# Reordered ending of the main-loop schedule, with last-batch position counts sharing the gate bank and the first tile's row scatter split in two

A Trainium2 kernel in raw Bass, reviewed for correctness before it was run.

## The reference

~~~python
import numpy as np
import jax
import jax.numpy as jnp
def _softmax(x, axis=-1):
    return jax.nn.softmax(x, axis=axis)
def _gelu(x):
    return jax.nn.gelu(x, approximate=True)
def _silu(x):
    return jax.nn.silu(x)
def _sigmoid(x):
    return jax.nn.sigmoid(x)
def _layernorm(x, axis=-1, eps=1e-05):
    m = jnp.mean(x, axis=axis, keepdims=True)
    v = jnp.var(x, axis=axis, keepdims=True)
    return (x - m) / jnp.sqrt(v + eps)
def _scatter_add(tgt, idx, src, axis=0):
    return tgt.at[idx].add(src)
def _segment_sum(src, seg, n):
    return jax.ops.segment_sum(src, seg, n)
kernel_name = 'mk_flamingo_gated_d2_seqx_r4_5016f5'
def setup_inputs(seed: int=0):
    np.random.seed(seed)
    _w = jnp.asarray
    def _rec_inputs():
        import jax
        import jax.numpy as jnp
        _rk = jax.random.key(seed)
        x = 7.22e-05 + 1 * jax.random.normal(jax.random.fold_in(_rk, 1), (8, 256, 512), jnp.float32)
        _lenS = 256 - jax.random.randint(jax.random.fold_in(_rk, 7), (8,), 0, max(1, 256 // 4) + 1, jnp.int32)
        _lenS2 = 256 - jax.random.randint(jax.random.fold_in(_rk, 8), (8,), 0, max(1, 256 // 4) + 1, jnp.int32)
        _ctx_2048P = jax.random.normal(jax.random.fold_in(_rk, 11), (8, 16, 512), jnp.float32)
        _ctx_2048c = jax.random.dirichlet(jax.random.fold_in(_rk, 511), 0.3 * jnp.ones((16,), jnp.float32), (8, 256))
        _ctx_2048t = jnp.einsum('bsk,bkd->bsd', _ctx_2048c, _ctx_2048P)
        _ctx_2048t = _ctx_2048t * jax.lax.rsqrt(jnp.mean(jnp.square(_ctx_2048t)) + 1e-12) * 0.953939
        ctx_2048 = 4.13588e-05 + 0.999923 * (_ctx_2048t + 0.3 * jax.random.normal(jax.random.fold_in(_rk, 611), (8, 256, 512), jnp.float32))
        _g = jax.random.normal(jax.random.fold_in(_rk, 9001), (2, 2), jnp.float32)
        _g = jnp.sign(_g) * jnp.maximum(jnp.abs(_g), 1.0) + (_g == 0) * 1.0
        g_xattn = _g[0]
        g_ffn = _g[1]
        return (x, ctx_2048, g_xattn, g_ffn)
    x, ctx_2048, g_xattn, g_ffn = _rec_inputs()
    def _L0_xattn_setup():
        import jax, jax.numpy as jnp
        import numpy as np
        B, S, DIM, HD = (4, 256, 512, 128)
        H = DIM // HD
        GN_EPS = 0.001
        def _decay_masks(n_heads, seq_len):
            gam = 1.0 - 2.0 ** (-5.0 - jnp.arange(n_heads, dtype=jnp.float32))
            idx = jnp.arange(seq_len, dtype=jnp.float32)
            expo = idx[None, :] - idx[:, None]
            D = jnp.where(expo[None, :, :] <= 0, gam[:, None, None] ** expo[None, :, :], 0.0)
            return D / jnp.sqrt(D.sum(axis=-1))[:, None, :]
        key = jax.random.key(seed)
        ks = jax.random.split(key, 8)
        x = jax.random.normal(ks[0], (B, S, DIM), dtype=jnp.float32)
        k = jax.random.normal(ks[1], (B, S, DIM), dtype=jnp.float32)
        v = jax.random.normal(ks[2], (B, S, DIM), dtype=jnp.float32)
        Wh = jax.random.normal(ks[3], (H, HD, HD), dtype=jnp.float32) / np.sqrt(HD)
        wg_w = jax.random.normal(ks[4], (DIM, DIM), dtype=jnp.float32) / np.sqrt(DIM)
        wo_w = jax.random.normal(ks[5], (DIM, DIM), dtype=jnp.float32) / np.sqrt(DIM)
        gn_gamma = jnp.ones((DIM,), dtype=jnp.float32)
        gn_beta = jnp.zeros((DIM,), dtype=jnp.float32)
        return {'x': x, 'k': k, 'v': v, 'Wh': Wh, 'wg_w': wg_w, 'wo_w': wo_w, 'gn_gamma': gn_gamma, 'gn_beta': gn_beta}
    _L0_xattn_all = _L0_xattn_setup()
    _L0_xattn_in = {k: v for k, v in _L0_xattn_all.items() if k in ('Wh', 'wg_w', 'wo_w', 'gn_gamma', 'gn_beta')}
    del _L0_xattn_all
    def _L0_ffn_setup():
        import jax, jax.numpy as jnp
        import numpy as np
        DIM = 512
        N_EXPERTS = 8
        TOP_K = 2
        key = jax.random.key(seed)
        ks = jax.random.split(key, 5)
        x = jax.random.normal(ks[0], (4, 1024, DIM), dtype=jnp.float32)
        W_up = jax.random.normal(ks[1], (DIM, DIM), dtype=jnp.float32) * (1.0 / np.sqrt(DIM))
        W_down = jax.random.normal(ks[2], (DIM, DIM), dtype=jnp.float32) * (1.0 / np.sqrt(DIM))
        W_gate = jax.random.normal(ks[3], (N_EXPERTS, DIM), dtype=jnp.float32) * (1.0 / np.sqrt(DIM))
        W_expert = jax.random.normal(ks[4], (DIM, DIM), dtype=jnp.float32) * (1.0 / np.sqrt(DIM))
        return {'x': x, 'W_up': W_up, 'W_down': W_down, 'W_gate': W_gate, 'W_expert': W_expert}
    _L0_ffn_all = _L0_ffn_setup()
    _L0_ffn_in = {k: v for k, v in _L0_ffn_all.items() if k in ('W_up', 'W_down', 'W_gate', 'W_expert')}
    del _L0_ffn_all
    def _L1_xattn_setup():
        import jax, jax.numpy as jnp
        import numpy as np
        N_HEAD = 8
        key = jax.random.key(seed)
        k1, k2, k3 = jax.random.split(key, 3)
        b, d, m = (4, 256, 512)
        c, n = (256, 512)
        q = jax.random.normal(k1, (b, d, m), dtype=jnp.float32)
        k = jax.random.normal(k2, (d // d * b, d, n), dtype=jnp.float32).reshape(b, d, n)
        v = jax.random.normal(k3, (b, c, n), dtype=jnp.float32)
        return {'q': q, 'k': k, 'v': v}
    _L1_xattn_all = _L1_xattn_setup()
    _L1_xattn_in = {k: v for k, v in _L1_xattn_all.items() if k in ()}
    del _L1_xattn_all
    def _L1_ffn_setup():
        import jax, jax.numpy as jnp
        import numpy as np
        TOPK = 6
        CAP = 256
        ROUTE_SCALE = 1.0
        key = jax.random.key(seed)
        k = jax.random.split(key, 6)
        B, T, C = (2, 512, 512)
        E, H, HS = (64, 64, 128)
        std = 0.01
        return {'x': jax.random.normal(k[0], (B, T, C), jnp.float32), 'w_gate': jax.random.normal(k[1], (C, E), jnp.float32) * std, 'w_shared_up': jax.random.normal(k[2], (C, 2 * HS), jnp.float32) * std, 'w_shared_down': jax.random.normal(k[3], (HS, C), jnp.float32) * std, 'w_up': jax.random.normal(k[4], (E, C, 2 * H), jnp.float32) * std, 'w_down': jax.random.normal(k[5], (E, H, C), jnp.float32) * std}
    _L1_ffn_all = _L1_ffn_setup()
    _L1_ffn_in = {k: v for k, v in _L1_ffn_all.items() if k in ('w_gate', 'w_shared_up', 'w_shared_down', 'w_up', 'w_down')}
    del _L1_ffn_all
    return {'x': x, 'ctx_2048': ctx_2048, 'g_xattn': g_xattn, 'g_ffn': g_ffn, 'L0_xattn_Wh': _L0_xattn_in['Wh'], 'L0_xattn_wg_w': _L0_xattn_in['wg_w'], 'L0_xattn_wo_w': _L0_xattn_in['wo_w'], 'L0_xattn_gn_gamma': _L0_xattn_in['gn_gamma'], 'L0_xattn_gn_beta': _L0_xattn_in['gn_beta'], 'L0_ffn_W_up': _L0_ffn_in['W_up'], 'L0_ffn_W_down': _L0_ffn_in['W_down'], 'L0_ffn_W_gate': _L0_ffn_in['W_gate'], 'L0_ffn_W_expert': _L0_ffn_in['W_expert'], 'L1_ffn_w_gate': _L1_ffn_in['w_gate'], 'L1_ffn_w_shared_up': _L1_ffn_in['w_shared_up'], 'L1_ffn_w_shared_down': _L1_ffn_in['w_shared_down'], 'L1_ffn_w_up': _L1_ffn_in['w_up'], 'L1_ffn_w_down': _L1_ffn_in['w_down']}
def reference(x, ctx_2048, g_xattn, g_ffn, L0_xattn_Wh, L0_xattn_wg_w, L0_xattn_wo_w, L0_xattn_gn_gamma, L0_xattn_gn_beta, L0_ffn_W_up, L0_ffn_W_down, L0_ffn_W_gate, L0_ffn_W_expert, L1_ffn_w_gate, L1_ffn_w_shared_up, L1_ffn_w_shared_down, L1_ffn_w_up, L1_ffn_w_down):
    import jax
    import jax.numpy as jnp
    def _L0_xattn_ref(x, k, v, Wh, wg_w, wo_w, gn_gamma, gn_beta):
        import jax, jax.numpy as jnp
        import numpy as np
        B, S, DIM, HD = (4, 256, 512, 128)
        H = DIM // HD
        GN_EPS = 0.001
        def _decay_masks(n_heads, seq_len):
            gam = 1.0 - 2.0 ** (-5.0 - jnp.arange(n_heads, dtype=jnp.float32))
            idx = jnp.arange(seq_len, dtype=jnp.float32)
            expo = idx[None, :] - idx[:, None]
            D = jnp.where(expo[None, :, :] <= 0, gam[:, None, None] ** expo[None, :, :], 0.0)
            return D / jnp.sqrt(D.sum(axis=-1))[:, None, :]
        b, s, dim = x.shape
        h, hd, _ = Wh.shape
        xh = x.reshape(b, s, h, hd)
        kh = k.reshape(b, s, h, hd)
        vh = v.reshape(b, s, h, hd)
        Q = jnp.einsum('bshd,hde->bshe', xh, Wh)
        K = jnp.einsum('bshd,hde->bshe', kh, Wh)
        V = jnp.einsum('bshd,hde->bshe', vh, Wh)
        scores = jnp.einsum('bshe,bthe->bhst', Q, K) / jnp.sqrt(jnp.float32(hd))
        Dn = _decay_masks(h, s)
        masked = scores * Dn[None, :, :, :]
        A = jnp.maximum(jnp.abs(masked.sum(axis=0)), 1.0)
        O = jnp.einsum('hst,bthe->bshe', A, V).reshape(b, s, dim)
        mu = O.mean(axis=-1, keepdims=True)
        var = O.var(axis=-1, keepdims=True)
        Y = (O - mu) / jnp.sqrt(var + GN_EPS) * gn_gamma + gn_beta
        W = jax.nn.relu(x @ wg_w)
        return W * Y @ wo_w
    def _L0_ffn_ref(x, W_up, W_down, W_gate, W_expert):
        import jax, jax.numpy as jnp
        import numpy as np
        DIM = 512
        N_EXPERTS = 8
        TOP_K = 2
        logits = jnp.einsum('bsd,ed->bse', x, W_gate)
        routing_weights, selected_experts = jax.lax.top_k(logits, TOP_K)
        shared_out = jnp.einsum('bsd,od->bso', jax.nn.relu(jnp.einsum('bsd,od->bso', x, W_up)), W_down)
        rw = jax.nn.softmax(routing_weights, axis=-1)
        expert_out = jnp.einsum('bsd,do->bso', x, W_expert)
        moe_out = jnp.sum(rw, axis=-1, keepdims=True) * expert_out
        return shared_out + moe_out
    def _L1_xattn_ref(q, k, v):
        import jax, jax.numpy as jnp
        import numpy as np
        N_HEAD = 8
        b, d, m = q.shape
        c = v.shape[1]
        h = N_HEAD
        qh = q.reshape(b * h, d // h, m)
        kh = k.reshape(b * h, d // h, -1)
        vh = v.reshape(b * h, c // h, -1)
        scale = 1.0 / jnp.sqrt(jnp.asarray(d // h, dtype=q.dtype))
        qk = jnp.einsum('bdm,bdn->bmn', qh, kh) * scale
        sm = jax.nn.softmax(qk, axis=-1)
        ret = jnp.einsum('bmn,bcn->bcm', sm, vh)
        return ret.reshape(b, c, m)
    def _L1_ffn_ref(x, w_gate, w_shared_up, w_shared_down, w_up, w_down):
        import jax, jax.numpy as jnp
        import numpy as np
        TOPK = 6
        CAP = 256
        ROUTE_SCALE = 1.0
        B, T, C = x.shape
        E = w_gate.shape[1]
        x_flat = x.reshape(-1, C)
        N = x_flat.shape[0]
        su = x_flat @ w_shared_up
        y_s, g_s = jnp.split(su, 2, axis=-1)
        shared = jax.nn.silu(g_s) * y_s @ w_shared_down
        scores = jax.nn.sigmoid(x_flat @ w_gate)
        _, topk_idx = jax.lax.top_k(scores, TOPK)
        w = jnp.take_along_axis(scores, topk_idx, axis=-1)
        w = w / w.sum(-1, keepdims=True) * ROUTE_SCALE
        flat_e = topk_idx.reshape(-1)
        oh = jax.nn.one_hot(flat_e, E, dtype=jnp.int32)
        pos = jnp.take_along_axis(jnp.cumsum(oh, axis=0), flat_e[:, None], axis=1)[:, 0] - 1
        valid = pos < CAP
        pos_c = jnp.where(valid, pos, CAP - 1)
        token_ids = jnp.repeat(jnp.arange(N), TOPK)
        x_disp = jnp.zeros((E, CAP, C), x.dtype).at[flat_e, pos].set(x_flat[token_ids], mode='drop')
        up = jnp.einsum('ecd,edh->ech', x_disp, w_up)
        g_r, v_r = jnp.split(up, 2, axis=-1)
        h_r = jax.nn.silu(g_r) * v_r
        out_r = jnp.einsum('ech,ehd->ecd', h_r, w_down)
        y_ts = out_r[flat_e, pos_c]
        y_ts = jnp.where(valid[:, None], y_ts, 0.0)
        routed = (y_ts.reshape(N, TOPK, C) * w[:, :, None]).sum(axis=1)
        return (shared + routed).reshape(B, T, C)
    x = x + jnp.tanh(g_xattn[0]) * _L0_xattn_ref(_layernorm(x, axis=-1), ctx_2048, ctx_2048, L0_xattn_Wh, L0_xattn_wg_w, L0_xattn_wo_w, L0_xattn_gn_gamma, L0_xattn_gn_beta)
    x = x + jnp.tanh(g_ffn[0]) * _L0_ffn_ref(_layernorm(x, axis=-1), L0_ffn_W_up, L0_ffn_W_down, L0_ffn_W_gate, L0_ffn_W_expert)
    x = x + jnp.tanh(g_xattn[1]) * _L1_xattn_ref(_layernorm(x, axis=-1), ctx_2048, ctx_2048)
    x = x + jnp.tanh(g_ffn[1]) * _L1_ffn_ref(_layernorm(x, axis=-1), L1_ffn_w_gate, L1_ffn_w_shared_up, L1_ffn_w_shared_down, L1_ffn_w_up, L1_ffn_w_down)
    return x
_drawn_inputs = setup_inputs
def setup_inputs(seed=0):
    import zlib
    import numpy as np
    out = dict(_drawn_inputs(seed))
    spreads = {'g_ffn': (-1.0, 0.6), 'L0_xattn_gn_gamma': (1.0, 0.2), 'L0_xattn_gn_beta': (0.0, 0.1)}
    factors = {'L0_ffn_W_gate': 8.0,
     'L1_ffn_w_gate': 8.0,
     'L1_ffn_w_shared_up': 8.0,
     'L1_ffn_w_shared_down': 8.0,
     'L1_ffn_w_up': 8.0,
     'L1_ffn_w_down': 8.0}
    for name, (base, spread) in spreads.items():
        noise = np.random.default_rng([zlib.crc32(name.encode()), seed]).standard_normal(out[name].shape)
        drawn = base * np.exp(spread * noise) if base else spread * noise
        out[name] = jnp.asarray(drawn.astype(out[name].dtype))
    for name, factor in factors.items():
        out[name] = (out[name] * factor).astype(out[name].dtype)
    return out
~~~

## The kernel before

This version passed the check below.

Parts that the change does not touch are left out, as marked.

~~~python
from contextlib import ExitStack
import numpy as np
import concourse.bass as bass
from concourse import mybir
F32 = mybir.dt.float32
BF16 = mybir.dt.bfloat16
U32 = mybir.dt.uint32
ALU = mybir.AluOpType
ACT = mybir.ActivationFunctionType
AX = mybir.AxisListType
P = 128
NB, S, D = 8, 256, 512
T = S // P
NT = NB * T
KC = D // P
H0 = 4
HS = 8
HD = S // HS
G = 4
NG = HS // G
E0 = 8
E1, HE, TOPK, CAP = 64, 64, 6, 256
HT = CAP // P
HC = 2 * HT
SH = 128
GN_EPS, LN_EPS = 1e-3, 1e-5
SCALE1 = float(1.0 / np.sqrt(np.float32(HD)))
ROWS_END = 1 << 15
NOWHERE = 1 << 20
PAIRS = E1 // 2
TAG = 8
XW = D + 2 * TAG
EX = E0 + D
MIX = D // 2 - E0
# ... lines 35 to 42 left out
def build(nc, io, out):
    dram = lambda name, shape, dt=F32: nc.dram_tensor(name, shape, dt, kind="Internal").ap()
# ... lines 45 to 50 left out
    with ExitStack() as outer:
        def sem(name):
            return outer.enter_context(nc.semaphore(name))
        def sb(name, shape, dt=F32, ctx=outer):
            return ctx.enter_context(nc.sbuf_tensor(name, shape, dt))
# ... lines 56 to 66 left out
        with ExitStack() as mid:
# ... lines 68 to 77 left out
            AT = sb("AT", [P, T, H0, S], ctx=mid)
# ... lines 79 to 89 left out
            banks = mid.enter_context(nc.psum_tensor("banks", [P, 2 * KC, D], F32))
# ... lines 91 to 131 left out
def setup_and_scores(nc, io, outer, mid, v):
# ... lines 133 to 135 left out
    sem = lambda n: outer.enter_context(nc.semaphore(n))
    sb = lambda n, s, d=F32: mid.enter_context(nc.sbuf_tensor(n, s, d))
# ... lines 138 to 169 left out
    def sync(sp):
# ... lines 171 to 188 left out
        load_x(1, 1)
        sp.dma_start(gates[:, :], io["gates"]).then_inc(gates_in, 16)
        load_ctx(1, 1)
        weights("gate_in", "wg", "gamma", "beta")
# ... lines 193 to 230 left out
    def scalar(act):
# ... lines 232 to 234 left out
        A = nc.scalar.activation
# ... lines 236 to 247 left out
        act.wait_ge(gates_in, 16)
        A(tg_x[:, :], gates[:, 0:2], ACT.Tanh).then_inc(tg_done, 1)
        A(tg_f[:, :], gates[:, 2:4], ACT.Tanh).then_inc(tg_done, 1)
        with act.Fori(0, NB // 2 - 1) as i:
            for u in range(2):
# ... lines 253 to 260 left out
    def vector(dve):
# ... lines 262 to 267 left out
        PER = 3
        with dve.Fori(0, NB // 2) as i:
            for u in range(2):
# ... lines 271 to 278 left out
                link(last, chain, base)
                nc.vector.tensor_scalar(veps[:, :], mv[:, :, 1], LN_EPS, None, ALU.add).then_inc(var_ok, 1)
                dve.wait_ge(xT_mm, at(i, u))
                dve.wait_ge(rstd_ok, at(i, u))
# ... lines 283 to 297 left out
        for j, part in enumerate(computed):
            dve.wait_ge(sc_chain, 2 + j)
            nc.vector.scalar_tensor_tensor(out=part(mask), in0=part(AT), scalar=-1.0, in1=part(AT), op0=ALU.mult, op1=ALU.max).then_inc(at_done, 1)
        for j, part in enumerate(computed):
            dve.wait_ge(at_done, 1 + j)
            nc.vector.tensor_scalar(part(AT), part(mask), 1.0, None, ALU.max).then_inc(at_done, 1)
        dve.wait_ge(at_done, 4)
    def tensor(pe):
# ... lines 306 to 356 left out
        queries(last_pair, 1)
        values(last_pair, 1)
        pe.wait_ge(q_ok, at(last_pair, 1))
        scores(last_pair, 1)
        for k in range(3):
            last = mm(pS[k][:, :], zeros[:, 0:P], zeros[:, :], start=False, stop=True, skip_group_check=True)
        last.then_inc(s_mm, 1)
    return dict(sync=sync, gpsimd=gpsimd, scalar=scalar, vector=vector, tensor=tensor)
ORDER = [(u.split("+")[0], int(u.split("+")[1])) for u in """
F.out0+0 T.S0+1 T.sum1a+2 T.sum1b+2 F.stats+0 T.V4+2 F.norm+0 T.V5+2 T.V6+2 T.Q7+2 F.out1+0 T.S1+1 T.sum1c+2 F.gateA+0 T.add0+2 F.turnA+0 F.turnB+0
R.x0+3 T.S2+1 T.V7+2 T.Z1+2 T.A1+2 R.acc+2 T.add1+2 T.cT+1 F.next+0 F.gateB+0 T.S3+1 T.P0+1 R.stats+2 F.x1a+0 R.keep+2 T.S4+1 T.M0+1 F.x1b+0 T.Q0+1
R.turnA+2 R.norm+2 F.stats2+0 R.turnB+2 F.norm2+0 T.Q1+1 T.V0+1 F.turn2A+0 F.turn2B+0 R.gates+2 T.S5+1 R.top+2 F.best+0 F.mix+0 R.x1+3 T.S6+1 F.upA+0
T.S7+1 F.upB+0 T.Q2+1 F.weight+0 T.P1+1 F.expert0+0 F.expert1+0 R.slots+2 T.sum0a+1 R.x2+3 T.M1+1 R.weigh+2 T.Q3+1 F.down0+0 F.keys+0 R.pos+2 R.x3+3
T.Q4+1 F.down1+0 T.Q5+1 T.sum0b+1 T.sum0c+1 T.V1+1 T.V2+1 F.stats3+0 T.Z0+1 T.V3+1 F.norm3+0 T.A0+1 T.Q6+1
""".split()]
STEPS = 7
ENDING = [(u.split("/")[0], int(u.split("/")[1])) for u in """
F.out0/7 R.x0/4 T.S0/6 F.out1/7 T.sum1a/5 F.stats/7 T.add0/5 T.S1/6 F.norm/7 F.gateA/7 T.Q7/5 T.cT/6 T.sum1b/5 F.turnA/7 T.V4/5 T.sum1c/5 T.V5/5
T.S2/6 F.turnB/7 F.gateB/7 T.S3/6 T.P0/6 T.Z1/5 T.V6/5 R.x1/4 T.V7/5 T.S4/6 T.add1/5 T.A1/5 T.M0/6 R.stats/5 F.x1a/7 T.Q0/6 F.x1b/7 T.Q1/6 R.norm/5
F.stats2/7 T.V0/6 R.turnA/5 R.turnB/5 T.V1/6 F.norm2/7 T.S5/6 F.turn2A/7 F.turn2B/7 R.gates/5 T.S6/6 F.keys/7 F.mix/7 R.top/5 F.best/7 T.S7/6 T.P1/6
F.upA/7 T.Q2/6 F.weight/7 F.upB/7 F.expert0/7 T.Q3/6 T.M1/6 R.x2/4 R.weigh/5 F.expert1/7 T.sum0a/6 R.pos/5 T.V2/6 T.sum0b/6 T.Q4/6 R.keep/5 R.slots/5
F.down0/7 T.sum0c/6 T.Q5/6 F.down1/7 T.Q6/6 T.V3/6 T.Z0/6 T.Q7/6 R.x0/5 F.stats3/7 L.load/7 F.norm3/7 T.A0/6 R.x1/5 T.V4/6 T.V5/6 L.S0/7 T.add0/6
L.S1/7 L.S2/7 L.S3/7 R.acc/6 L.S4/7 L.P0/7 T.sum1a/6 L.S5/7 T.V6/6 L.M0/7 T.sum1b/6 T.sum1c/6 R.x3/4 T.A1/6 T.add1/6 T.Z1/6 T.V7/6 L.S6/7 L.up0/7
L.Q0/7 R.stats/6 T.cT/7 R.turnA/6 R.turnB/6 R.norm/6 L.S7/7 R.gates/6 L.Q1/7 L.V0/7 R.x2/5 R.pos/6 L.Q2/7 L.M1/7 R.x3/5 R.x0/6 L.V1/7 L.Q3/7 R.keep/6
L.P1/7 L.V2/7 L.Q4/7 L.V3/7 R.top/6 L.Q5/7 L.V4/7 R.weigh/6 L.Q6/7 L.V5/7 L.Q7/7 L.turn0/7 R.x1/6 L.V6/7 R.slots/6 L.V7/7 L.A0/7 L.add0/7 L.gates0/7
L.up1/7 L.stats0/7 R.x2/6 R.x3/6 L.add1/7 L.pos0/7 L.norm0/7 L.A1/7 L.top0/7 L.up2/7 L.stats1/7 F.next/7 L.slots0/7 L.rows0/7 L.turn1/7 R.acc/5
L.norm1/7 L.top1/7 L.gates1/7 L.pos1/7 L.up3/7 L.slots1/7 L.weigh1/7 L.rows1/7 L.weigh0/7
""".split()]
NW = 3
NP = 4
LB = NB - 1
LATE = (3, 4, 5, 6)
UPS = tuple(c for c in range(NB) if c not in LATE)
RELEASES = {
    "F.out0": ("n_ok", 2, 1), "F.out1": ("n_ok", 2, 2), "F.turnA": ("yT_ok", 2, 1), "F.turnB": ("yT_ok", 2, 2),
    "F.gateA": ("zT_ok", 2, 1), "F.gateB": ("zT_ok", 2, 2), "F.x1a": ("x1_ok", 2, 1), "F.x1b": ("x1_ok", 2, 2),
    "F.turn2A": ("x2T_ok", 2, 1), "F.turn2B": ("x2T_ok", 2, 2), "F.mix": ("mix_ok", 2, 2),
    "F.upA": ("uT_ok", 2, 1), "F.upB": ("uT_ok", 2, 2), "F.expert0": ("e_ok", 2, 1), "F.expert1": ("e_ok", 2, 2),
    "F.down0": ("x2_ok", 2, 1), "F.down1": ("x2_ok", 2, 2),
    "T.M0": ("mrow_ok", 2, 1), "T.M1": ("mrow_ok", 2, 2), "T.Z0": ("sums_ok", 2, 1), "T.Z1": ("sums_ok", 2, 2),
    "R.turnA": ("x4T_ok", 2, 1), "R.turnB": ("x4T_ok", 2, 2), "R.gates": ("mark_ok", 1, 1), "R.pos": ("route_ok", 1, 1),
    "L.M0": ("mrow_ok", 2, 1), "L.M1": ("mrow_ok", 2, 2), "L.V0": ("sums_ok", 2, 1), "L.V4": ("sums_ok", 2, 2),
    "L.turn0": ("x4T_ok", 2, 1), "L.turn1": ("x4T_ok", 2, 2), "L.gates0": ("mark_ok", 1, 1), "L.gates1": ("mark_ok", 1, 2),
    "L.pos0": ("route_ok", 1, 1), "L.pos1": ("route_ok", 1, 2),
} | {f"L.up{c}": ("raw_ok", 0, c + 1) for c in range(len(UPS))}
QUADS = {f"{p}.{u}{n}": (s, n + 1) for u, s in (("S", "mx_ok"), ("Q", "exp_ok")) for n in range(8) for p in "TL"}
def schedule():
    units = [(name, s - lag) for s in range(STEPS) for name, lag in ORDER if 0 <= s - lag < NB]
    units[units.index(("F.gateA", 0))] = ("G.gateA", 0)
    units[units.index(("F.gateB", 0))] = ("G.gateB", 0)
    units.insert(units.index(("F.out1", 0)) + 1, ("G.second", 0))
    early = {("F.x1b", 0): (("G.out0", 1), ("G.out1", 1)), ("F.weight", 0): (("F.stats", 1), ("F.norm", 1)),
             ("F.norm3", 0): (("F.turnA", 1), ("F.turnB", 1), ("F.gateA", 1))}
    moved = [(f"F.{n}", 1) for n in ("out0", "out1", "stats", "norm", "turnA", "turnB", "gateA")]
    units = [u for unit in units if unit not in moved for u in (unit, *early.get(unit, ()))]
    return [("G.first", 0)] + units + ENDING
SCHEDULE = schedule()
def occupants():
    placed, order = {}, []
    for name, b in SCHEDULE:
        if name in RELEASES:
            before = None
            if len(order) >= NW:
                old, c = order[-NW]
                s, per, k = RELEASES[old]
                before = (s, per * c + k)
            placed[name, b] = (len(order) % NW, before)
            order.append((name, b))
    return placed
def quad_holders():
    held, waits = ("n_ok", 4), {}
    for name, b in SCHEDULE:
        if name in QUADS:
            waits[name, b] = held
            s, k = QUADS[name]
            held = (s, 8 * b + k)
    return waits
WORK = occupants()
QUAD = quad_holders()
# ... lines 436 to 442 left out
def main_loop(nc, io, outer, mid, v):
    sem = lambda n: outer.enter_context(nc.semaphore(n))
    sb = lambda n, s, d=F32: mid.enter_context(nc.sbuf_tensor(n, s, d))
# ... lines 446 to 502 left out
    pV = banks[:, G + NW, :]
    def bank(name, b):
        return work[WORK[name, b][0]]
    def out_bank(t, b):
        return quad[:, t, :] if b == 1 else bank(f"F.out{t}", b)
    halves = lambda t: t[:, :].rearrange("p (k s) -> p k s", k=2)
    W = {}
# ... lines 510 to 536 left out
    def sync(sp):
# ... lines 538 to 552 left out
        def r_acc(b):
            if b == NB - 2:
                first_pairs()
            sp.wait_ge(W["x3_ok"], 2 * b + 2)
            sp.dma_start(acc_d[b * T:(b + 1) * T, :, :].rearrange("t p d -> p t d"), acc[b % 2][:, :, :]).then_inc(W[f"accst{b % 2}"], 16)
        def r_keep(b):
            sp.wait_ge(W["x4T_ok"], 2 * b + 2)
            sp.dma_start(nrT_d[b, :, :].rearrange("p (k s) -> p k s", k=KC), normRT[:, :, :]).then_inc(W["nr_kept"], 16)
        def shared_rows(b):
# ... lines 562 to 567 left out
    def gpsimd(pool):
# ... lines 569 to 590 left out
        def sum_up(g, n):
            s = KC * g + n
            def stage(b):
# ... lines 594 to 597 left out
                if n == 1:
                    since(pool, W["z_mm"], 2 * b + g)
                    first = probs[(s - 1) % NP]
                    if g == 1 and b < LB:
                        pool.wait_ge(W["q_ok"], 2 * b + 4)
                else:
                    pool.wait_ge(W["sum_ok"], 3 * (2 * b + g) + n - 1)
                    first = psum0
                for q in range(G):
                    ins = g_.tensor_tensor(psum0[:, q, :], first[:, q, :], probs[s % NP][:, q, :], ALU.add)
                ins.then_inc(W["sum_ok"], 1)
            return stage
        def add(g):
            def stage(b):
                pool.wait_ge(W["att_ok"], 2 * b + g + 1)
                since(pool, W[f"accst{b % 2}"], 16 * (b // 2))
                g_.tensor_tensor(acc[b % 2][:, g, :], xs[b % 2][:, g, :], att[:, :], ALU.add).then_inc(W["x3_ok"], 1)
            return stage
        def send_row(b, t, k):
            g_.indirect_dma_start(out=xs_d, out_offset=bass.IndirectOffsetOnAxis(ap=xaddr[b % 2][:, t, k:k + 1], axis=0),
                                  in_=normR[b % 2][:, t, :], in_offset=None, bounds_check=E1 * CAP - 1,
                                  oob_is_err=False).then_inc(W[f"xscat{b % 2}"], 16)
        def send_rows(n):
            def stage(b):
                if n == 0:
                    pool.wait_ge(W["route_ok"], b + 1)
                    if b == 0:
                        pool.wait_ge(W["xs_zero"], 16 * PAIRS)
                per = T * TOPK // 4
                for j in range(n * per, (n + 1) * per):
                    send_row(b, j // TOPK, j % TOPK)
            return stage
        def last_rows(t):
            def stage(b):
                pool.wait_ge(W["route_ok"], last(b, t))
                for k in range(TOPK):
                    send_row(b, t, k)
            return stage
        steps({"R.stats": r_rsqrt, "F.stats": f_rsqrt(1), "F.stats2": f_rsqrt(2), "F.stats3": f_rsqrt(3),
               "T.add0": add(0), "T.add1": add(1), "T.sum0a": sum_up(0, 1), "T.sum0b": sum_up(0, 2), "T.sum0c": sum_up(0, 3),
               "T.sum1a": sum_up(1, 1), "T.sum1b": sum_up(1, 2), "T.sum1c": sum_up(1, 3),
               "R.x0": send_rows(0), "R.x1": send_rows(1), "R.x2": send_rows(2), "R.x3": send_rows(3),
               "L.add0": add(0), "L.add1": add(1), "L.stats0": last_rsqrt(0), "L.stats1": last_rsqrt(1),
               "L.rows0": last_rows(0), "L.rows1": last_rows(1)})
    def scalar(act):
        A = nc.scalar.activation
        act.wait_ge(consts_ok, 5)
        def f_affine(half):
            def stage(b):
                if b == 0:
                    act.wait_ge(v["gate_in"], 16 * 3)
                act.wait_ge(W["nT_mm"], 2 * b + half + 1)
                p = halves(bank(f"F.turn{'AB'[half]}", b))
                for j in range(2):
                    k = 2 * half + j
                    done = A(hT[:, k, :], p[:, j, :], ACT.Identity, bias=beta[:, k:k + 1], scale=gamma[:, k:k + 1])
                done.then_inc(W["yT_ok"], 1)
            return stage
        def f_turn2(half):
            def stage(b):
                act.wait_ge(W["x2T_mm"], 2 * b + half + 1)
                A(normT[:, 2 * half:2 * half + 2, :], halves(bank(f"F.turn2{'AB'[half]}", b)), ACT.Copy).then_inc(W["x2T_ok"], 1)
            return stage
        def f_best(b):
            act.wait_ge(W["gap_ok"], b + 1)
            p = halves(bank("F.mix", b))
            for t in range(T):
                done = A(p[:, t, 0:1], m8[:, t, 0:1], ACT.Exp, bias=m8[:, t, 1:2], scale=-1.0)
            done.then_inc(W["egap_ok"], 1)
        def f_up(half):
            def stage(b):
                act.wait_ge(W["up_mm"], 2 * b + half + 1)
                A(hT[:, 2 * half:2 * half + 2, :], halves(bank(f"F.up{'AB'[half]}", b)), ACT.Relu).then_inc(W["uT_ok"], 1)
            return stage
        def rows_of(g):
            def stage(b):
                act.wait_ge(W["mT_mm"], 2 * b + g + 1)
                A(mrow[g][:, :], bank(f"{'TL'[b == LB]}.M{g}", b)[:, :].bitcast(BF16)[:, 0:D], ACT.Copy).then_inc(W["mrow_ok"], 1)
            return stage
        def exps(s):
# ... lines 678 to 702 left out
        def r_turn(half):
            def stage(b):
                act.wait_ge(W["x4T_mm"], 2 * b + half + 1)
                since(act, W["nr_kept"], 16 * b)
                A(normRT[:, 2 * half:2 * half + 2, :], halves(bank(f"R.turn{'AB'[half]}", b)), ACT.Copy).then_inc(W["x4T_ok"], 1)
            return stage
        def r_exps(part):
            def stage(b):
                each, ts, n = tiles(b, part)
                act.wait_ge(W["top_ok"], n)
                A(etop[:, ts, :], top[:, ts, :], ACT.Exp, scale=-1.0).then_inc(W["etop_ok"], 1)
                act.wait_ge(W["etop_ok"], 2 * n - 1)
                A(etop[:, ts, :], etop[:, ts, :], ACT.Identity, bias=ones32[:, 0:1]).then_inc(W["etop_ok"], 1)
            return stage
        def last_turn(t):
            def stage(b):
                act.wait_ge(W["x4T_mm"], 2 * b + t + 1)
                act.wait_ge(W["nr_kept"], 16 * b)
                A(normRT[:, :, t * P:(t + 1) * P], bank(f"L.turn{t}", b)[:, :].rearrange("p (k s) -> p k s", k=KC), ACT.Copy).then_inc(W["x4T_ok"], 1)
            return stage
        def clear(rows, p, done):
# ... lines 724 to 747 left out
        def shared_raw(c):
            def stage(b):
                act.wait_ge(W["su_mm"], c + 1)
                A(raw[c], bank(f"L.up{c}", b)[:, :], ACT.Copy).then_inc(W["raw_ok"], 1)
            return stage
        for c in range(len(UPS)):
# ... lines 754 to 756 left out
    def vector(dve):
        V = nc.vector
# ... lines 759 to 766 left out
        def moments(stream, st, mv, veps, ok):
            for t in range(T):
                ins = V.bn_aggr(mv[:, t, :], st[:, t, :])
            link(stream, ins)
            V.tensor_scalar(veps[:, :], mv[:, :, 1], (GN_EPS if ok == "f_var1" else LN_EPS), None, ALU.add).then_inc(W[ok[:5]], 1)
        def f_stats(b):
            for t in range(T):
# ... lines 774 to 894 left out
        def last_stats(t):
            def stage(b):
                dve.wait_ge(W["x3_ok"], 2 * b + t + 1)
                link("r", V.bn_stats(stR[:, t, :], acc[b % 2][:, t, :]))
                link("r", V.bn_aggr(mvR[:, t, :], stR[:, t, :]))
                V.tensor_scalar(vepsR[:, t:t + 1], mvR[:, t, 1:2], LN_EPS, None, ALU.add).then_inc(W["r_var"], 1)
            return stage
        def next_tokens(b):
            V.tensor_scalar(tokk[b % 2], tokk[b % 2], float(2 * TOPK * S), None, ALU.add)
        def last_norm(t):
            def stage(b):
                dve.wait_ge(W["r_rstd_ok"], last(b, t))
                if t == 0:
                    dve.wait_ge(W[f"xscat{b % 2}"], 16 * T * TOPK * (b // 2))
                    dve.wait_ge(W["x4T_mm"], 2 * b)
                V.tensor_scalar(normR[b % 2][:, t, 0:D], acc[b % 2][:, t, :], mvR[:, t, 0:1], rstdR[:, t:t + 1],
# ... lines 911 to 914 left out
        def r_norm(b):
# ... lines 916 to 918 left out
            for t in range(T):
                V.tensor_scalar(normR[b % 2][:, t, 0:D], acc[b % 2][:, t, :], mvR[:, t, 0:1], rstdR[:, t:t + 1],
                                ALU.subtract, ALU.mult).then_inc(W["x4n_ok"], 1)
            if b >= 2:
                next_tokens(b)
        def r_top(part):
            def stage(b):
                each, ts, n = tiles(b, part)
                if b == 0:
                    dve.wait_ge(W["zero_ok"], 6)
                dve.wait_ge(W["gt_mm"], n)
                gates = lambda t: bank("R.gates", b) if part is None else bank(f"L.gates{t}", b)
                logits = lambda t: gates(t)[:, t * E1:(t + 1) * E1] if part is None else gates(t)[:, 0:E1]
                found = lambda t: gates(t)[:, E1 * T + t * TAG:E1 * T + (t + 1) * TAG]
                m0, mw = E1 * T + TAG * T, E1 + TAG
                marked = lambda t: gates(t)[:, m0 + t * mw:m0 + (t + 1) * mw]
                for t in each:
                    ins = V.max(top[:, t, :], logits(t))
                link("r", ins)
                for t in each:
                    ins = V.max_index(found(t).bitcast(U32), top[:, t, :], logits(t))
                ins.then_inc(W["top_ok"], 1)
                dve.wait_ge(W["top_ok"], n)
                for t in each:
                    ins = V.tensor_copy(topf[b % 2][:, t, 0:TOPK], found(t)[:, 0:TOPK].bitcast(U32))
                link("r", ins)
                for t in each:
                    ins = V.match_replace(out=marked(t), in_to_replace=topf[b % 2][:, t, :], in_values=iota_e[:, :], imm_value=-1.0)
                link("r", ins)
                for t in each:
                    ins = V.tensor_scalar(chosen16[:, t, :], marked(t)[:, 0:E1], 0.0, None, ALU.is_lt)
                ins.then_inc(W["m_ok"], 1)
                if part is None:
                    link("r", V.scalar_tensor_tensor(out=cum16[(b + 1) % 2][:, :], in0=marked(0)[:, 0:E1], scalar=0.0,
                                                     in1=cum16[b % 2][:, :], op0=ALU.is_lt, op1=ALU.add))
                    V.scalar_tensor_tensor(out=cum16[(b + 1) % 2][:, :], in0=marked(1)[:, 0:E1], scalar=0.0,
                                           in1=cum16[(b + 1) % 2][:, :], op0=ALU.is_lt, op1=ALU.add)
                for t in each:
                    ins = V.scalar_tensor_tensor(out=room[:, t, :], in0=marked(t)[:, 0:E1], scalar=0.0, in1=place_e[:, :],
                                                 op0=ALU.is_lt, op1=ALU.mult)
                ins.then_inc(W["mark_ok"], 1)
            return stage
        def r_slots(part):
            def stage(b):
                each, ts, n = tiles(b, part)
                u = b % 2
                dve.wait_ge(W["pos_mm"], n)
                dve.wait_ge(W["mark_ok"], n)
                held = bank("R.pos" if part is None else f"L.pos{part}", b)
                p = held[:, 0:len(each) * E1].rearrange("p (t e) -> p t e", t=len(each))
                slot8 = held[:, E1 * T:E1 * T + 8 * len(each)].rearrange("p (t k) -> p t k", t=len(each))
                link("r", V.tensor_tensor(left[:, ts, :], room[:, ts, :], p, ALU.subtract))
                link("r", V.scalar_tensor_tensor(out=slot[:, ts, :], in0=p, scalar=float(CAP), in1=left[:, ts, :], op0=ALU.is_lt, op1=ALU.mult))
                for k, t in enumerate(each):
                    ins = V.max(slot8[:, k, :], slot[:, t, :])
                link("r", ins)
                if part != 1:
                    since(dve, W[f"xscat{u}"], 16 * T * TOPK * (b // 2))
                V.tensor_scalar(xaddr[u][:, ts, :], slot8[:, :, 0:TOPK], -1.0, float(ROWS_END), ALU.mult, ALU.add).then_inc(W["route_ok"], 1)
            return stage
        def r_weigh(part):
            def stage(b):
                each, ts, n = tiles(b, part)
                dve.wait_ge(W["etop_ok"], 2 * n)
                link("r", V.reciprocal(sig[:, ts, :], etop[:, ts, :]))
                link("r", V.tensor_reduce(wsum[:, 0, ts], sig[:, ts, 0:TOPK], axis=AX.X, op=ALU.add))
                link("r", V.reciprocal(wsum[:, 1, ts], wsum[:, 0, ts]))
                for t in each:
                    V.tensor_scalar(comb_all[:, b * T + t, :], sig[:, t, 0:TOPK], wsum[:, 1, t:t + 1], tg_f[:, 1:2], ALU.mult, ALU.mult)
            return stage
        stages = {"G.gateA": f_gate(0), "G.gateB": f_gate(1), "F.stats": f_stats, "F.norm": f_norm, "F.stats2": f_stats2, "F.norm2": f_norm2, "F.best": f_best, "F.weight": f_weight,
                  "F.stats3": f_stats3, "F.norm3": f_norm3, "T.P0": parts(0), "T.P1": parts(1), "T.A0": attended(0), "T.A1": attended(1),
                  "R.stats": r_stats, "R.norm": r_norm, "R.top": r_top(None), "R.slots": r_slots(None), "R.weigh": r_weigh(None),
                  "L.P0": parts(0), "L.P1": parts(1), "L.A0": attended(0), "L.A1": attended(1)}
        for t in range(T):
            stages[f"F.gate{'AB'[t]}"] = f_gate(t)
            stages[f"F.x1{'ab'[t]}"] = f_res1(t)
            stages[f"F.expert{t}"] = f_expert(t)
            stages[f"F.down{t}"] = f_down(t)
            stages[f"L.stats{t}"] = last_stats(t)
            stages[f"L.norm{t}"] = last_norm(t)
            stages[f"L.top{t}"] = r_top(t)
            stages[f"L.slots{t}"] = r_slots(t)
            stages[f"L.weigh{t}"] = r_weigh(t)
        for n in range(KC * NG):
            stages[f"T.S{n}"] = stages[f"L.S{n}"] = maxima(n)
        steps(stages)
    def tensor(pe):
        mm, tr = nc.tensor.matmul, nc.tensor.transpose
        def open_bank(name, b):
            k, before = WORK[name, b]
            if before:
                pe.wait_ge(W[before[0]], before[1])
            return work[k]
        def open_quad(name, b):
            if QUAD[name, b]:
                s, n = QUAD[name, b]
                pe.wait_ge(W[s], n)
        def transposes(dst, src, half, ready, first):
            for t in range(T):
                pe.wait_ge(ready, first + t)
# ... lines 1020 to 1022 left out
            return ins
        def by_rows(dst, lhs, w, t, ready=None, first=0):
            for k in range(KC):
                if ready and k % 2 == 0:
                    pe.wait_ge(ready, first + k // 2)
                ins = mm(dst, lhs[:, k, t * P:(t + 1) * P], w[:, k, :], start=(k == 0), stop=(k == KC - 1))
            return ins
        def by_features(dst, w, rhs, half, ready=None, first=0):
            for j in range(2):
                o = 2 * half + j
# ... lines 1033 to 1052 left out
        def f_turn(half):
            def stage(b):
                transposes(open_bank(f"F.turn{'AB'[half]}", b), norm, half, W["n_ok"], 2 * b + 1).then_inc(W["nT_mm"], 1)
            return stage
        def f_gate(half):
            def stage(b):
                if half == 0:
                    pe.wait_ge(W["xnT_in"], 16 * (b + 1))
                by_features(open_bank(f"F.gate{'AB'[half]}", b), wg, xnT, half).then_inc(W["gate_mm"], 1)
            return stage
        def first_gate(b):
# ... lines 1064 to 1068 left out
        def f_x1(t):
            def stage(b):
                if b == 0:
                    pe.wait_ge(v["wo_in"], 16)
                by_rows(open_bank(f"F.x1{'ab'[t]}", b)[:, :], zT, wo, t, W["zT_ok"], 2 * b + 1).then_inc(W["x1_mm"], 1)
            return stage
        def f_turn2(half):
            def stage(b):
                transposes(open_bank(f"F.turn2{'AB'[half]}", b), norm, half, W["x2n_ok"], 2 * b + 1).then_inc(W["x2T_mm"], 1)
            return stage
        def f_mix(b):
# ... lines 1080 to 1085 left out
        def f_up(half):
            def stage(b):
                if b == 0:
                    pe.wait_ge(v["ffn_in"], 16 * 3)
                by_features(open_bank(f"F.up{'AB'[half]}", b), wupT, normT, half, W["x2T_ok"], 2 * b + 1).then_inc(W["up_mm"], 1)
            return stage
        def f_expert(t):
            def stage(b):
                pe.wait_ge(W["x2T_ok"], 2 * b + 2)
                by_rows(open_bank(f"F.expert{t}", b)[:, 0:D - MIX], normT, wmix[:, :, D // 2:EX], t).then_inc(W["ex_mm"], 1)
            return stage
        def f_down(t):
            def stage(b):
                by_rows(open_bank(f"F.down{t}", b)[:, :], hT, wdnT, t, W["uT_ok"], 2 * b + 1).then_inc(W["dn_mm"], 1)
            return stage
        def scores(n):
# ... lines 1102 to 1164 left out
        def sums(g):
            def stage(b):
                dst = open_bank(f"T.Z{g}", b)
                pe.wait_ge(W["sum_ok"], 3 * (2 * b + g) + 3)
                for q in range(G):
                    ins = mm(dst[q * HD:(q + 1) * HD, :], ones32[:, :], psum0[:, q, :], start=True, stop=True)
                ins.then_inc(W["z_mm"], 1)
            return stage
        def r_turn(half):
            def stage(b):
                if b == 0:
                    pe.wait_ge(v["route_in"], 16 * 3)
                transposes(open_bank(f"R.turn{'AB'[half]}", b), normR[b % 2], half, W["x4n_ok"], 2 * b + 1).then_inc(W["x4T_mm"], 1)
            return stage
        def r_gates(b):
            pe.wait_ge(W["x4T_ok"], 2 * b + 2)
            dst = open_bank("R.gates", b)
            for t in range(T):
                ins = by_rows(dst[:, t * E1:(t + 1) * E1], normRT, wg1, t)
            ins.then_inc(W["gt_mm"], 1)
        def last_turn(t):
            def stage(b):
                pe.wait_ge(W["x4n_ok"], 2 * b + t + 1)
                dst = open_bank(f"L.turn{t}", b)
                for k in range(KC):
                    ins = tr(dst[:, k * P:(k + 1) * P], normR[b % 2][:, t, k * P:(k + 1) * P], ident[:, :])
                ins.then_inc(W["x4T_mm"], 1)
            return stage
        def last_gates(t):
            def stage(b):
                pe.wait_ge(W["x4T_ok"], 2 * b + t + 1)
                by_rows(open_bank(f"L.gates{t}", b)[:, 0:E1], normRT, wg1, t).then_inc(W["gt_mm"], 1)
            return stage
        def last_pos(t):
            def stage(b):
                pe.wait_ge(W["m_ok"], last(b, t))
                dst = open_bank(f"L.pos{t}", b)
                mm(dst[:, 0:E1], before16[:, :], chosen16[:, t, :], start=True, stop=False)
                if t == 1:
                    mm(dst[:, 0:E1], ones16[:, :], chosen16[:, 0, :], start=False, stop=False)
                mm(dst[:, 0:E1], ones16[:, :], cum16[b % 2][:, :], start=False, stop=True).then_inc(W["pos_mm"], 1)
            return stage
        def shared_up(c):
            def stage(b):
                if c == 0:
                    pe.wait_ge(W["nr_in"], 16 * (len(UPS) - 1))
                if UPS[c] == LB:
                    pe.wait_ge(W["x4T_ok"], 2 * b + 2)
                by_features(open_bank(f"L.up{c}", b), wsu, normRT if UPS[c] == LB else nrT[c], 0).then_inc(W["su_mm"], 1)
            return stage
        def r_pos(b):
            pe.wait_ge(W["m_ok"], b + 1)
            dst = open_bank("R.pos", b)
            for t in range(T):
                mm(dst[:, t * E1:(t + 1) * E1], before16[:, :], chosen16[:, t, :], start=True, stop=False)
                if t == 1:
                    mm(dst[:, t * E1:(t + 1) * E1], ones16[:, :], chosen16[:, 0, :], start=False, stop=False)
                ins = mm(dst[:, t * E1:(t + 1) * E1], ones16[:, :], cum16[b % 2][:, :], start=False, stop=True)
            ins.then_inc(W["pos_mm"], 1)
        stages = {"G.first": first_gate, "G.second": second_gate, "F.mix": f_mix, "T.M0": rows_of(0), "T.M1": rows_of(1), "T.Z0": sums(0), "T.Z1": sums(1),
                  "R.gates": r_gates, "R.pos": r_pos, "L.M0": rows_of(0), "L.M1": rows_of(1)}
        for t in range(T):
            c = "AB"[t]
            stages[f"F.out{t}"] = stages[f"G.out{t}"] = f_out(t)
            stages[f"F.turn{c}"] = f_turn(t)
            stages[f"F.gate{c}"] = f_gate(t)
            stages[f"F.x1{'ab'[t]}"] = f_x1(t)
            stages[f"F.turn2{c}"] = f_turn2(t)
            stages[f"F.up{c}"] = f_up(t)
# ... lines 1234 to 1236 left out
            stages[f"L.turn{t}"] = last_turn(t)
            stages[f"L.gates{t}"] = last_gates(t)
            stages[f"L.pos{t}"] = last_pos(t)
        for c in range(len(UPS)):
            stages[f"L.up{c}"] = shared_up(c)
# ... lines 1242 to 1267 left out
def experts(nc, io, out, outer, mid, v):
    XB, OB = 4, 4
    HC = HT * 2
    HALF = TOPK // 2
    sem = lambda n: outer.enter_context(nc.semaphore(n))
    sb = lambda n, s, d=F32: mid.enter_context(nc.sbuf_tensor(n, s, d))
# ... lines 1274 to 1301 left out
    def sync(sp):
# ... lines 1303 to 1312 left out
        def load_acc(n):
            per = NT // 4
            if n == 0:
                sp.wait_ge(W["shT_ok"], len(UPS))
                for u in range(2):
                    sp.wait_ge(W[f"accst{u}"], 16 * (NB // 2))
            sp.dma_start(acc[:, n * per:(n + 1) * per, :], acc_d[n * per:(n + 1) * per, :, :].rearrange("i p d -> p i d")).then_inc(acc_in, 16)
        def load_part(j):
            u = j % (XB + OB)
            i, h = j // 2, j % 2
            since(sp, (half_mm, half_ok)[h], i - (XB + OB) // 2 + 1)
            sp.dma_start(parts[u][:, 0:HALF, :], y_d[i * P * TOPK:(i + 1) * P * TOPK, :].rearrange("(p k) d -> p k d", k=TOPK)[:, h * HALF:(h + 1) * HALF, :]).then_inc(part_in[u], 16)
        for u in range(2):
            sp.wait_ge(W[f"xscat{u}"], 16 * T * TOPK * (NB // 2))
        sp.wait_ge(W["pv_mm"], 8 * NB)
        for p in range(XB):
# ... lines 1329 to 1359 left out
    def scalar(act):
        A = nc.scalar.activation
# ... lines 1362 to 1369 left out
        def evicted(p, t):
# ... lines 1371 to 1373 left out
            A(eo[p % OB][:, t, :], ring[slot_of["down", p, t, 0]][:, :], ACT.Copy).then_inc(oA_ok, 1)
        act.wait_ge(W["y_zero"], 16 * (NB * S * TOPK // (P * HC)))
        for u in range(2):
            act.wait_ge(W[f"accst{u}"], 16 * (NB // 2))
# ... lines 1378 to 1406 left out
        for i in range(NT):
            if i + 1 < NT:
                scaled(i + 1)
            act.wait_ge(part_ok, i + 1)
            act.dma_start(out.rearrange("b (t p) d -> (b t) p d", p=P)[i, :, :], acc[:, i, :]).then_inc(out_st, 16)
        act.wait_ge(out_st, 16 * NT)
    def vector(dve):
        V = nc.vector
# ... lines 1415 to 1418 left out
        def identify(p):
# ... lines 1420 to 1427 left out
            dve.wait_ge(id_chain, 2 * p + 2)
            V.tensor_scalar(ids[:, HC * p:HC * (p + 1)], place[:, :], float(NOWHERE), None, ALU.add).then_inc(id_ok, 1)
        def hidden(p):
            dve.wait_ge(gate_ok, p + 1)
# ... lines 1432 to 1469 left out
        for i in range(NT):
# ... lines 1471 to 1483 left out
            dve.wait_ge(half_mm, i + 1)
            V.tensor_tensor(acc[:, i, :], acc[:, i, :], pD[i % HC][:, :], ALU.add).then_inc(part_ok, 1)
    def tensor(pe):
        mm, tr = nc.tensor.matmul, nc.tensor.transpose
# ... lines 1488 to 1526 left out
        for p in range(2):
            for e in range(2):
                transpose(p, e)
                if p == 0 and e == 1:
                    pe.wait_ge(W["x4T_ok"], T * NB)
                    pe.wait_ge(W["sums_ok"], T * NB)
                    pe.wait_ge(W["mark_ok"], NB - 1 + T)
                    pe.wait_ge(W["route_ok"], NB - 1 + T)
                    pe.wait_ge(W["raw_ok"], len(UPS))
        pe.wait_ge(W["kept_ok"], 2 * NB)
# ... lines 1537 to 1578 left out
_SHAPE = (NB, S, D)
# ... lines 1580 to 1582 left out
def kernel(x, ctx_2048, g_xattn, g_ffn, L0_xattn_Wh, L0_xattn_wg_w, L0_xattn_wo_w, L0_xattn_gn_gamma,
# ... lines 1584 to 1590 left out
    arrays = {
# ... lines 1592 to 1594 left out
        "gates": c(np.concatenate([np.tile(a(g_xattn)[None, :], (P, 1)), np.tile(a(g_ffn)[None, :], (P, 1))], axis=1)),
# ... lines 1596 to 1612 left out
    io = {n: nc.dram_tensor("in_" + n, t.shape, F32, kind="ExternalInput").ap() for n, t in arrays.items()}
    out = nc.dram_tensor("out", _SHAPE, F32, kind="ExternalOutput").ap()
# ... lines 1615 to 1618 left out
~~~

## The change

The tail of the last batch is rearranged so that tile 0's add, norm, routing and row scatter run while the second attention group is still in progress. The `L.pos` counts no longer take a slot of their own in the three-bank rotation. They go into the upper half of the `L.gates` bank, which is now released by `route_ok` instead of `mark_ok`. The tile 0 scatter is split into `L.rows0a` and `L.rows0b` so that GpSimd can do `L.add1` and the second rsqrt in between.

~~~diff
--- before.py
+++ after.py
@@ -377,11 +377,11 @@
 F.upA/7 T.Q2/6 F.weight/7 F.upB/7 F.expert0/7 T.Q3/6 T.M1/6 R.x2/4 R.weigh/5 F.expert1/7 T.sum0a/6 R.pos/5 T.V2/6 T.sum0b/6 T.Q4/6 R.keep/5 R.slots/5
 F.down0/7 T.sum0c/6 T.Q5/6 F.down1/7 T.Q6/6 T.V3/6 T.Z0/6 T.Q7/6 R.x0/5 F.stats3/7 L.load/7 F.norm3/7 T.A0/6 R.x1/5 T.V4/6 T.V5/6 L.S0/7 T.add0/6
 L.S1/7 L.S2/7 L.S3/7 R.acc/6 L.S4/7 L.P0/7 T.sum1a/6 L.S5/7 T.V6/6 L.M0/7 T.sum1b/6 T.sum1c/6 R.x3/4 T.A1/6 T.add1/6 T.Z1/6 T.V7/6 L.S6/7 L.up0/7
 L.Q0/7 R.stats/6 T.cT/7 R.turnA/6 R.turnB/6 R.norm/6 L.S7/7 R.gates/6 L.Q1/7 L.V0/7 R.x2/5 R.pos/6 L.Q2/7 L.M1/7 R.x3/5 R.x0/6 L.V1/7 L.Q3/7 R.keep/6
-L.P1/7 L.V2/7 L.Q4/7 L.V3/7 R.top/6 L.Q5/7 L.V4/7 R.weigh/6 L.Q6/7 L.V5/7 L.Q7/7 L.turn0/7 R.x1/6 L.V6/7 R.slots/6 L.V7/7 L.A0/7 L.add0/7 L.gates0/7
-L.up1/7 L.stats0/7 R.x2/6 R.x3/6 L.add1/7 L.pos0/7 L.norm0/7 L.A1/7 L.top0/7 L.up2/7 L.stats1/7 F.next/7 L.slots0/7 L.rows0/7 L.turn1/7 R.acc/5
-L.norm1/7 L.top1/7 L.gates1/7 L.pos1/7 L.up3/7 L.slots1/7 L.weigh1/7 L.rows1/7 L.weigh0/7
+L.P1/7 L.V2/7 L.Q4/7 L.V3/7 R.top/6 L.Q5/7 L.V4/7 R.weigh/6 R.slots/6 R.x1/6 R.x2/6 L.A0/7 L.add0/7 L.stats0/7 F.next/7 R.acc/5 R.x3/6 L.norm0/7
+L.Q6/7 L.V5/7 L.turn0/7 L.Q7/7 L.gates0/7 L.V6/7 L.top0/7 L.pos0/7 L.V7/7 L.slots0/7 L.A1/7 L.rows0a/7 L.add1/7 L.up1/7 L.stats1/7 L.rows0b/7
+L.norm1/7 L.turn1/7 L.gates1/7 L.top1/7 L.pos1/7 L.up2/7 L.up3/7 L.slots1/7 L.rows1/7 L.weigh1/7 L.weigh0/7
 """.split()]
 NW = 3
 NP = 4
 LB = NB - 1
@@ -395,10 +395,9 @@
     "F.down0": ("x2_ok", 2, 1), "F.down1": ("x2_ok", 2, 2),
     "T.M0": ("mrow_ok", 2, 1), "T.M1": ("mrow_ok", 2, 2), "T.Z0": ("sums_ok", 2, 1), "T.Z1": ("sums_ok", 2, 2),
     "R.turnA": ("x4T_ok", 2, 1), "R.turnB": ("x4T_ok", 2, 2), "R.gates": ("mark_ok", 1, 1), "R.pos": ("route_ok", 1, 1),
     "L.M0": ("mrow_ok", 2, 1), "L.M1": ("mrow_ok", 2, 2), "L.V0": ("sums_ok", 2, 1), "L.V4": ("sums_ok", 2, 2),
-    "L.turn0": ("x4T_ok", 2, 1), "L.turn1": ("x4T_ok", 2, 2), "L.gates0": ("mark_ok", 1, 1), "L.gates1": ("mark_ok", 1, 2),
-    "L.pos0": ("route_ok", 1, 1), "L.pos1": ("route_ok", 1, 2),
+    "L.turn0": ("x4T_ok", 2, 1), "L.turn1": ("x4T_ok", 2, 2), "L.gates0": ("route_ok", 1, 1), "L.gates1": ("route_ok", 1, 2),
 } | {f"L.up{c}": ("raw_ok", 0, c + 1) for c in range(len(UPS))}
 QUADS = {f"{p}.{u}{n}": (s, n + 1) for u, s in (("S", "mx_ok"), ("Q", "exp_ok")) for n in range(8) for p in "TL"}
 def schedule():
     units = [(name, s - lag) for s in range(STEPS) for name, lag in ORDER if 0 <= s - lag < NB]
@@ -626,20 +625,20 @@
                 per = T * TOPK // 4
                 for j in range(n * per, (n + 1) * per):
                     send_row(b, j // TOPK, j % TOPK)
             return stage
-        def last_rows(t):
+        def last_rows(t, ks):
             def stage(b):
                 pool.wait_ge(W["route_ok"], last(b, t))
-                for k in range(TOPK):
+                for k in ks:
                     send_row(b, t, k)
             return stage
         steps({"R.stats": r_rsqrt, "F.stats": f_rsqrt(1), "F.stats2": f_rsqrt(2), "F.stats3": f_rsqrt(3),
                "T.add0": add(0), "T.add1": add(1), "T.sum0a": sum_up(0, 1), "T.sum0b": sum_up(0, 2), "T.sum0c": sum_up(0, 3),
                "T.sum1a": sum_up(1, 1), "T.sum1b": sum_up(1, 2), "T.sum1c": sum_up(1, 3),
                "R.x0": send_rows(0), "R.x1": send_rows(1), "R.x2": send_rows(2), "R.x3": send_rows(3),
                "L.add0": add(0), "L.add1": add(1), "L.stats0": last_rsqrt(0), "L.stats1": last_rsqrt(1),
-               "L.rows0": last_rows(0), "L.rows1": last_rows(1)})
+               "L.rows0a": last_rows(0, range(2)), "L.rows0b": last_rows(0, range(2, TOPK)), "L.rows1": last_rows(1, range(TOPK))})
     def scalar(act):
         A = nc.scalar.activation
         act.wait_ge(consts_ok, 5)
         def f_affine(half):
@@ -963,9 +962,9 @@
                 each, ts, n = tiles(b, part)
                 u = b % 2
                 dve.wait_ge(W["pos_mm"], n)
                 dve.wait_ge(W["mark_ok"], n)
-                held = bank("R.pos" if part is None else f"L.pos{part}", b)
+                held = bank("R.pos", b) if part is None else bank(f"L.gates{part}", b)[:, D // 2:D]
                 p = held[:, 0:len(each) * E1].rearrange("p (t e) -> p t e", t=len(each))
                 slot8 = held[:, E1 * T:E1 * T + 8 * len(each)].rearrange("p (t k) -> p t k", t=len(each))
                 link("r", V.tensor_tensor(left[:, ts, :], room[:, ts, :], p, ALU.subtract))
                 link("r", V.scalar_tensor_tensor(out=slot[:, ts, :], in0=p, scalar=float(CAP), in1=left[:, ts, :], op0=ALU.is_lt, op1=ALU.mult))
@@ -1197,9 +1196,9 @@
             return stage
         def last_pos(t):
             def stage(b):
                 pe.wait_ge(W["m_ok"], last(b, t))
-                dst = open_bank(f"L.pos{t}", b)
+                dst = bank(f"L.gates{t}", b)[:, D // 2:D]
                 mm(dst[:, 0:E1], before16[:, :], chosen16[:, t, :], start=True, stop=False)
                 if t == 1:
                     mm(dst[:, 0:E1], ones16[:, :], chosen16[:, 0, :], start=False, stop=False)
                 mm(dst[:, 0:E1], ones16[:, :], cum16[b % 2][:, :], start=False, stop=True).then_inc(W["pos_mm"], 1)
~~~

## The check

The check is the build for the chip, then a run in the instruction-level simulator with its race detector on. The run must end, and the outputs must be finite and agree with the reference within bounds. The ways it can end:

A. it passes
B. a data race: two accesses to the same memory (SBUF, PSUM or DRAM) that nothing orders, a PSUM bank conflict among them
C. a semaphore race: a wait that different increments can meet, or an increment or clear that is not ordered with a wait and can change what the wait sees
D. deadlock or hang: instructions wait on each other for ever, whether the build finds the cycle, the simulator stops, or the run times out
E. NaN or inf turns up in an output or on the way
F. wrong values: finite, but they differ from the reference by more than the check allows
G. a read of memory that was never written or still holds another tile's data, or an access out of bounds
H. the build refuses the kernel: no space, an operand or instruction that the hardware rules do not allow, or a check of the builder such as low-precision accumulation
I. the chip stops the program with an error

## The review, before the run

**Shared gate/position bank (highest risk).** `last_pos` used to open its own bank. It now writes `bank(f"L.gates{t}", b)[:, D // 2:D]`, so the matmuls write columns 256:320 of the bank that VectorE works in during `r_top`.

Layout of that bank in `r_top(t)`, with E1=64, T=2, TAG=8:
- The logits are at 0:64.
- `found(t)` starts at 128 + 8t.
- `m0` = 128 + 16 = 144 and `mw` = 72, so `marked(0)` is 144:216 and `marked(1)` is 216:288.

For tile 1 the scratch does not end below 256. `marked(1)[:, 0:E1]` is 216:280, and the position matmul writes 256:320. Columns 256:280, the marks of experts 40 to 63, belong to both.

Ordering of the two accesses:
- VectorE writes `chosen16` from `marked` and increments `m_ok`.
- It then reads `marked(t)[:, 0:E1]` a second time to build `room`, and only that instruction increments `mark_ok`.
- TensorE in `last_pos` waits only on `pe.wait_ge(W["m_ok"], last(b, t))`.

`m_ok` therefore fires before the last read of the marks, and the matmul with `start=True` may run beside it. While the position bank was separate, `m_ok` was enough, because it covers `chosen16` in SBUF.

Nothing else on TensorE supplies the missing order. `L.pos1` follows `L.gates1` directly, and `L.gates1` waits on `route_ok` 8 from tile 0, which says nothing about tile 1's `mark_ok`. Before `L.pos0` stands `L.V6`, which depends on the exponentials. `r_slots` does wait on `mark_ok`, but that is the VectorE side, after the damage.

Tile 0 overlaps no bytes (144:208 against 256:320), yet it is still a TensorE write beside a VectorE read of one bank on the same partitions. The Trainium skill's PSUM page calls that a collision even at disjoint columns. Tile 1 is a plain overlap as well. If the matmul lands first, non-negative counts replace the −1 marks, `room` becomes 0 for experts 40 to 63, and their rows go astray. The unordered pair itself comes first.

**Bank rotation, NW = 3.** The new order is L.V0 a, R.pos/6 b, L.M1 c, L.V4 a, L.turn0 b, L.gates0 c, L.up1 a, L.turn1 b, L.gates1 c, L.up2 a, L.up3 b.
- L.turn0 waits `route_ok` 7 and L.gates0 waits `mrow_ok` 16.
- L.up1 waits `sums_ok` 16, L.turn1 `x4T_ok` 15 and L.gates1 `route_ok` 8.
- L.up2 waits `raw_ok` 2 and L.up3 `x4T_ok` 16.

All of these come from stages that do not depend on the waiter. The move of the release to `route_ok` is right, since the last read of `slot8` increments it.

**Deadlock.**
- Tile 0's chain runs L.A0, L.add0, L.stats0, L.norm0, L.turn0, L.gates0, L.top0, L.pos0, L.slots0.
- Then come L.A1, L.add1 and the tile 1 chain. The visible per-engine orders agree with this.
- `L.rows0a` waits `route_ok` 8 before `L.add1`, and `L.slots0` precedes `L.A1` on VectorE.
- `L.add0` needs `accst1` 48 from `R.acc/5`. The sync stages keep their relative order. No cycle was found.

**Scatter counts.** `range(2)` plus `range(2, TOPK)` gives 6 rows for tile 0, and tile 1 gives 6. That keeps 12 × 16 increments per batch on `xscat1`. Both halves wait `route_ok`.

**Buffers.** `normR[1]`, `xaddr[1]` and `chosen16` are rewritten only after the same waits as before (`xscat1` 576, `x4T_mm` 14, `pos_mm` of batch 6 through `R.slots/6`).

**Shapes and rules.** `held` is 256 columns, `p` uses 0:64 and `slot8` 128:136. The matmul output stays in one bank. `V.tensor_tensor(left…)` still has a single PSUM input.

**Least trusted:** `last_pos` waiting on `m_ok` while it writes the bank that `room` is still reading.

Chances: A 5, B 86, C 1, D 3, E 0.5, F 3, G 0.5, H 0.5, I 0.5.

Forecast: B.

## The result

The version failed with a data race.

~~~text
PsumBankConflict: PSUM bank conflict (core 0): PE WRITE(banks) and the earlier DVE READ(banks) both use PSUM bank 6, partitions 0-31, and nothing orders them: the earlier instruction is DVE instruction #790 and engine PE is only synchronized with DVE instructions through #789. Two engines may not access one 2048-byte PSUM bank within the same 32-partition quadrant at the same time, reads included and whether or not their bytes overlap (here partitions 0-127 on DVE and 0-127 on PE): the bank is one single-ported RAM per partition and the hardware does not arbitrate. On trn2 the NEFF runs to completion and NRT reports TRAINIUM_NC_ERROR_TYPE_PSUM_COLLISION (NRT_EXEC_COMPLETED_WITH_ERR, code 1004), a colliding read can return corrupted data and a colliding Activation or DVE write is mostly dropped; measured for every pairing of a PE write, an Activation read or write and a DVE read or write in one block, clean across quadrants and across banks. Order the two with a semaphore wait, or put them on different banks. (neuron-cc's scheduler fences such pairs, in a pass concourse does not run; Tile serializes the accesses to each PSUM bank.)
Prior Instruction I-4550 : DVE TensorScalarPtr out=[dt.float32@r_room_set:[[128, 128], [1, 64]]] in=[dt.float32@banks_set+3216:[[4096, 128], [1, 64]], 0, dt.float32@place_e_set:[[64, 128], [1, 64]]] op0=AluOpType.is_lt reverse0=False op1=AluOpType.mult reverse1=False apply_transpose=False is_tensor_scalar_addr=False is_scalar_tensor_tensor=True is_tensor_tensor_scan=False negate_second_output=False  update:S[b_mark_ok]++1
Current Instruction I-8466 :  PE Matmult wait:S[b_m_ok]>=8 out=[dt.float32@banks_set+3328:[[4096, 128], [1, 64]]] in=[dt.bfloat16@r_chosen16_set:[[128, 128], [1, 64]], dt.bfloat16@before16_set:[[128, 128], [1, 128]]] start_tensor_calc=True stop_tensor_calc=False tile_size=(128, 128) tile_position=(0, 0) 
~~~

## The repair

A later version passed the same check. Against the failing version:

~~~diff
--- before.py
+++ after.py
@@ -1190,19 +1190,19 @@
                 ins.then_inc(W["x4T_mm"], 1)
             return stage
         def last_gates(t):
             def stage(b):
                 pe.wait_ge(W["x4T_ok"], 2 * b + t + 1)
                 by_rows(open_bank(f"L.gates{t}", b)[:, 0:E1], normRT, wg1, t).then_inc(W["gt_mm"], 1)
             return stage
         def last_pos(t):
             def stage(b):
-                pe.wait_ge(W["m_ok"], last(b, t))
+                pe.wait_ge(W["mark_ok"], last(b, t))
                 dst = bank(f"L.gates{t}", b)[:, D // 2:D]
                 mm(dst[:, 0:E1], before16[:, :], chosen16[:, t, :], start=True, stop=False)
                 if t == 1:
                     mm(dst[:, 0:E1], ones16[:, :], chosen16[:, 0, :], start=False, stop=False)
                 mm(dst[:, 0:E1], ones16[:, :], cum16[b % 2][:, :], start=False, stop=True).then_inc(W["pos_mm"], 1)
             return stage
         def shared_up(c):
             def stage(b):
                 if c == 0:
~~~

## Why

The change moves the last batch's position counts into a bank that VectorE is still using, and keeps a wait that was sized for a separate bank.

In the version before, `last_pos` opened its own bank with `open_bank(f"L.pos{t}", b)`. The only thing it needed from the last batch's `r_top` was `chosen16` in SBUF. The increment on `m_ok` sits on the instruction that writes `chosen16`, so `pe.wait_ge(W["m_ok"], last(b, t))` was enough.

After the change the destination is `bank(f"L.gates{t}", b)[:, D // 2:D]`. That bank also holds the scratch of `r_top`: the logits, `found` and `marked`. In the last batch `r_top` reads each tile's `marked` twice. The first read makes `chosen16` and increments `m_ok`. The second read makes `room` from `marked(t)[:, 0:E1]` and increments `mark_ok`. For a single tile, where `part` is not None, the `cum16` updates are skipped, so the `room` instruction comes directly after the one that increments `m_ok`. That fits the message: PE is synchronized through DVE #789, and the conflicting read is #790.

The offsets identify the pair. In a row of 4096 elements, bank 6 starts at 6 × 512 = 3072.
- The DVE read at 3216 is column 144. `m0` = 64·2 + 8·2 = 144, so this is `marked(0)`, columns 144 to 207.
- The PE write at 3328 is column 256, which is `D // 2`.
- The PE wait is `b_m_ok` >= 8. Batches 0 to 6 increment `m_ok` once each, and tile 0 of batch 7 makes it 8.

So this is `L.pos0` of the last batch against the `room` instruction of `L.top0`. Their bytes are disjoint. The objection is to two engines in one bank on the same partitions with nothing between them.

Tile 1 would be worse. `marked(1)` starts at 144 + 72 = 216, so its 64 marks occupy columns 216 to 279, and the matmul writes 256 to 319. Columns 256 to 279 belong to both. The run stopped at tile 0, so no run shows that pair.

The repair is one line: `last_pos` waits on `mark_ok` instead of `m_ok`. Both semaphores get one increment per call of `r_top`, so the same `last(b, t)` is the right count, 8 and then 9. `mark_ok` rides on the last instruction of `r_top` that touches the bank, and that instruction follows the `chosen16` write on the same engine, so the old requirement is still covered. This orders the write after the read for both tiles. It is a cure, not a way of quieting the checker. It adds no cycle, since nothing in a tile's `r_top` waits on that tile's position matmul, and the later version passed.

The rest of the change is not the cause. The repair leaves the reordered `ENDING`, the split into `L.rows0a` and `L.rows0b`, and the `L.gates` release by `route_ok` as they were. The release by `route_ok` is right, because `r_slots` goes on using the shared bank until the instruction that increments `route_ok`. `r_pos` may keep its wait on `m_ok`, since it still opens its own bank, `R.pos`.

## On a chip

Yes, when the two accesses overlap in time. The Trainium skill's PSUM page reports that a TensorE write beside a VectorE read of one bank and quadrant raises a collision error even at disjoint columns, and that the read mostly gets wrong data, which here could corrupt `room`. By the code's arithmetic, tile 1 would also overwrite the marks of experts 40 to 63 if the matmul landed first.

## The review in hindsight

The review was right in letter and cause. The deciding step was to list both reads of `marked` in `r_top` and see which semaphore each increments: "`m_ok` therefore fires before the last read of the marks". It then checked the other TensorE waits nearby for an order that might come by chance and found none.

It also kept the tile 0 case, although the bytes there are disjoint, with "it is still a TensorE write beside a VectorE read of one bank on the same partitions". That is the pair the tool reported. In that section it gave more space to the byte overlap of tile 1, which the run never reached, but the arithmetic there is correct. The place it named as least trusted is the line the repair changes.

## What to carry to other kernels

When a buffer is merged into a PSUM bank that already has users, check again every wait in front of the new writer. A semaphore that marks "my input is ready" does not mark "the bank's other engine has finished with it". Look for the last instruction of each other engine that touches the bank before the new writer, and check that a wait covers it as well as the writer's inputs. Disjoint columns are no excuse: per the PSUM page, order is needed per bank and 32-partition quadrant.
